# A change to a kernel

A Trainium2 kernel in raw Bass. Each change is traced through the code before it is run; then its result is given, and at the end why.

## The inputs

The reference program's inputs, by name, type and shape:

~~~text
x: float32 [4096, 128]
adj: int32 [4096, 4096]
L0_gnn_W_gcn: float32 [127, 127]
L0_gnn_W_att: float32 [128, 128]
L0_gnn_a_att: float32 [256, 1]
L0_ffn_Wg: float32 [128, 8]
L0_ffn_bg: float32 [8]
L0_ffn_W1: float32 [8, 128, 512]
L0_ffn_b1: float32 [8, 512]
L0_ffn_W2: float32 [8, 512, 128]
L0_ffn_b2: float32 [8, 128]
~~~

## The kernel

This version passes the check below. Parts that the changes do not touch are left out, as marked.

~~~python
from contextlib import ExitStack
import numpy as np
import concourse.bass as bass
from concourse import mybir
F32 = mybir.dt.float32
F32R = mybir.dt.float32r
BF16 = mybir.dt.bfloat16
I32 = mybir.dt.int32
U32 = mybir.dt.uint32
ALU = mybir.AluOpType
ACT = mybir.ActivationFunctionType
AX_X = mybir.AxisListType.X
P = 128
N = 4096
D = 128
NT = N // P
GB = 4
NB = NT // GB
DC = D - 1
G = D + 1
E = 8
H = 512
HK = H // P
TOP = 2
REGION = N + P
SLOTS = 72
SPARE = SLOTS - TOP * N // P
ROW = D + 2
LN_EPS = 1e-5
THETA_MIN = float(np.float32(1.0 + 1e-7))
CL = THETA_MIN ** 2 - 1.0
ROOT_CL = CL ** 0.5
NORM2_MIN = 1e-30
SPREAD_MAX = 50.0
LN_SCALE = 2.0 ** 36
HALF_LN_SCALE = 18.0 * float(np.log(2.0))
CH = NT // 4
FCH = 4
NP = 8
PJ = NT // NP
QW = GB * P
PW = PJ * QW
RAWS = 4
PIECES = NB * NP
AHEAD = NP + RAWS
ZERO_PIECES = NB - 1
PARTS = 2
PART = F32R
class Steps:
    def __init__(self, eng, sem, start=0):
        self.eng, self.sem, self.base, self.n = eng, sem, start, 0
    def value(self):
        return self.base + self.n
    def did(self, ins):
        ins.then_inc(self.sem, 1)
        self.n += 1
    def settle(self):
        self.eng.wait_ge(self.sem, self.base + self.n)
    def step(self, ins):
        self.did(ins)
        self.settle()
def gnn_moe_kernel(nc, x_rows, xT_in, adjT, wg_in, wgT_in, wa_in, waT_in, a2_in, gate_in, bg_in, w1_in, b1_in, w2_in, b2_in, out):
    disp = nc.dram_tensor("disp", [E * REGION + SPARE * P, ROW], F32).ap()
    unit = nc.dram_tensor("unit", [2 * ZERO_PIECES + 1, P, PW], I32).ap()
    planes = nc.dram_tensor("planes", [TOP * N + (E + SPARE) * P, D], F32).ap()
    with ExitStack() as ctx:
        def sb(name, shape, dt=F32):
            return ctx.enter_context(nc.sbuf_tensor(name, shape, dt))
        def sem(name):
            return ctx.enter_context(nc.semaphore(name))
        RAW, MASK, GS, SCR, XS = 0, 32768, 98304, 98304 + PARTS * NT * D * mybir.dt.size(PART), 0
        XS = SCR + 16640
        base = (nc.sbuf_base + 31) // 32 * 32
        arena = sb("arena", [P, (XS + NT * D * 4) // 4])
        def at(name, shape, dt, offset):
            return nc.alloc_sbuf_tensor_at(name, shape, dt, offset=base + offset)
        x = at("x", [P, NT, D], F32, XS)
        raw = at("raw", [P, RAWS, PW], I32, RAW)
        mask = at("mask", [P, NP, PW], PART, MASK)
        g = at("g", [P, PARTS, NT, D], PART, GS)
        xT = at("xT", [P, N], F32, GS)[:]
        gf = at("gf", [P, NT, D], F32, SCR)
# ... lines 83 to 100 left out
        grp = at("grp", [P, 5, P], F32, MASK + 16384)
        onesf, part_max, diag, row_max, h_sum = (grp[:, i, :] for i in range(5))
        gres = at("gres", [P, NT, D], F32, MASK + 32768)[:]
        unitz = at("unitz", [P, PW], I32, RAW)[:]
        unitd = at("unitd", [P, PJ, QW], I32, RAW + 8192)
        unitds = unitd[:].rearrange("p a i -> p (a i)")
        b1t = sb("b1t", [P, E * HK])
        b2b = sb("b2b", [P, E * D])
        spare = sb("spare", [P, SPARE, ROW])[:]
# ... lines 110 to 116 left out
        ident = sb("ident", [P, P])
# ... lines 118 to 128 left out
        nhalf = sb("nhalf", [P, 1])
# ... lines 130 to 137 left out
        vec = sb("vec", [P, 29, NT])
# ... lines 139 to 153 left out
        slot = sb("slot", [P, 2, TOP * GB], U32)
# ... lines 155 to 159 left out
        cnt = sb("cnt", [P, 5, E])
        cnti = sb("cnti", [P, 2, E], I32)
        yid = sb("yid", [P, 4], U32)
        carry = sb("carry", [P, 1])
        still = sb("still", [P, 6])
        cmpb = sb("cmpb", [P, SLOTS, E])[:]
        pad = sb("pad", [P, E, ROW])[:]
        ps = [ctx.enter_context(nc.psum_tensor(f"ps{i}", [P, 512], F32)) for i in range(8)]
# ... lines 168 to 170 left out
        s_adj = [sem(f"adj_in{i}") for i in range(RAWS)]
# ... lines 172 to 202 left out
        s_wr = sem("wide_rows_taken")
        s_wv = sem("wide_dve_steps")
        s_wu = sem("wide_identity")
        s_wk = sem("wide_first_masks")
        s_wuo = sem("wide_identity_out")
        s_ww = [sem(f"wide_window_in{k}") for k in range(RAWS)]
        s_gt = sem("g_tiles")
        s_gf = sem("g_full")
        s_gr = sem("g_rest")
        s_gp = [sem(f"g_part{k}") for k in range(PARTS)]
        s_mask = sem("mask_ready")
        s_at = sem("pieces_done")
        s_ev = sem("sums_evicted")
        s_po = sem("sums_turned")
        s_pf = sem("attention_taken")
# ... lines 218 to 271 left out
        block = ctx.enter_context(nc.Block())
        @block.sync
        def _(sp):
            def batch_rows(b, q):
                return adjT[bass.ds(GB * b, GB), :, PJ * P * q:PJ * P * (q + 1)].rearrange("k p n -> p k n")
            def piece(slot):
                return raw[:, slot, :].rearrange("p (k n) -> p k n", k=GB)
            sp.dma_start(waT[:], waT_in).then_inc(s_small, 16)
            sp.dma_start(a2[:], a2_in).then_inc(s_small, 16)
            sp.dma_start(wgT[0:DC, :], wgT_in).then_inc(s_small, 16)
            sp.dma_start(waq[0:DC, 0:D], wa_in).then_inc(s_small, 16)
            sp.dma_start(vraw[:, 0:DC], wg_in).then_inc(s_small, 16)
            for c in range(4):
                sp.dma_start(x[:, CH * c:CH * c + CH, :], x_rows[:, CH * c:CH * c + CH, :]).then_inc(s_x[c], 16)
                sp.dma_start(xT[:, 1024 * c:1024 * (c + 1)], xT_in[:, 1024 * c:1024 * (c + 1)]).then_inc(s_xT[c], 16)
            for n in range(RAWS):
                sp.dma_start(piece(n), batch_rows(0, n)).then_inc(s_adj[n], 16)
            sp.dma_start(gatew[:], gate_in).then_inc(s_gw, 16)
            sp.dma_start(bgb[:], bg_in.partition_broadcast(P)).then_inc(s_gw, 16)
            sp.dma_start(b1t[:], b1_in).then_inc(s_w, 16)
            sp.dma_start(b2b[:], b2_in.partition_broadcast(P)).then_inc(s_w, 16)
            for n in range(RAWS, AHEAD):
                sp.wait_ge(s_mask, n - RAWS + 1)
                sp.dma_start(piece(n % RAWS), batch_rows(n // NP, n % NP)).then_inc(s_adj[n % RAWS], 16)
            sp.wait_ge(s_flag, 1)
            wide = sp.value_load(flagi[0:1, 0:1], min_val=0, max_val=1)
            with sp.If(wide > 0):
                for k in range(RAWS):
                    sp.wait_ge(s_adj[k], 16 * (AHEAD // RAWS))
                with sp.Fori(0, NT) as t:
                    src = adjT[bass.ds(t, 1)].rearrange("a p n -> (a p) n")
                    sp.wait_ge(s_wr, t)
                    sp.dma_start(wide_adj, src).then_inc(s_wa, 16)
                sp.wait_ge(s_wu, 1)
                for n in range(2 * ZERO_PIECES + 1):
                    sp.dma_start(unit[n], unitds if n == ZERO_PIECES else unitz).then_inc(s_wuo, 16)
                sp.wait_ge(s_wuo, 16 * (2 * ZERO_PIECES + 1))
                for n in range(NP, AHEAD):
                    at_n = ZERO_PIECES + n // NP - n % NP
                    sp.dma_start(raw[:, n % RAWS, :], unit[at_n]).then_inc(s_ww[n % RAWS], 16)
                sp.wait_ge(s_wk, 1)
                for n in range(AHEAD, 2 * NP):
                    at_n = ZERO_PIECES + n // NP - n % NP
                    sp.wait_ge(s_mask, n - RAWS + 1)
                    sp.dma_start(raw[:, n % RAWS, :], unit[at_n]).then_inc(s_adj[n % RAWS], 16)
                with sp.Fori(2, NB) as b:
                    for q in range(NP):
                        src = unit[bass.ds(b + (ZERO_PIECES - q), 1)].rearrange("a p n -> (a p) n")
                        sp.wait_ge(s_mask, NP * b + (q - RAWS + 1))
                        sp.dma_start(raw[:, q % RAWS, :], src).then_inc(s_adj[q % RAWS], 16)
            with sp.Else():
                for n in range(AHEAD, 2 * NP):
                    sp.wait_ge(s_mask, n - RAWS + 1)
                    sp.dma_start(piece(n % RAWS), batch_rows(n // NP, n % NP)).then_inc(s_adj[n % RAWS], 16)
                with sp.Fori(2, NB) as b:
                    for q in range(NP):
                        src = batch_rows(b, q)
                        sp.wait_ge(s_mask, NP * b + (q - RAWS + 1))
                        sp.dma_start(piece(q % RAWS), src).then_inc(s_adj[q % RAWS], 16)
            sp.wait_ge(s_mask, PIECES - 2)
            sp.dma_start(w1, w1_in).then_inc(s_w, 16)
            sp.wait_ge(s_mask, PIECES)
            sp.dma_start(w2, w2_in).then_inc(s_w, 16)
            sp.wait_ge(s_pad, 1)
            for e in range(E):
                last = sp.value_load(padrow[0:1, e:e + 1], min_val=0, max_val=E * REGION - P)
                sp.dma_start(disp[bass.ds(last, P), :], pad[:, e, :]).then_inc(s_pd, 16)
            sp.wait_ge(s_spare, 16)
            sp.wait_ge(s_tab, 1)
            for i in range(2):
                sp.wait_ge(s_sc[i], 16 * TOP * GB * NB // 2)
            sp.wait_ge(s_pd, 16 * E)
            def load(s, j):
                rb = sp.value_load(tabi[0:1, 0, bass.ds(s, 1)], min_val=0, max_val=E * REGION + (SPARE - 1) * P)
                sp.dma_start(xs[:, j, :], disp[bass.ds(rb, P), :]).then_inc(s_xsw[j], 16)
            sp.wait_ge(s_at, PIECES)
            for s in range(8):
                load(s, s)
            with sp.Fori(1, SLOTS // 8) as o:
# ... lines 351 to 368 left out
        def _(pool):
            st = Steps(pool, s_pc)
            st.did(pool.memset(ident[:], 0.0))
            st.did(pool.memset(ones[:], 1.0))
            st.did(pool.memset(onesb[:], 1.0))
            st.did(pool.memset(nhalf[:], -HALF_LN_SCALE))
            st.did(pool.memset(hsum[:, D:G], float(N)))
            st.did(pool.memset(spare, 0.0))
            st.did(pool.memset(pad, 0.0))
            st.did(pool.iota(ia[:, 0:NT], pattern=[[P, NT]], base=0, channel_multiplier=1))
            st.settle()
            pool.affine_select(out=ident[:], in_=ident[:], compare_op=ALU.not_equal, fill=1.0,
                               base=0, pattern=[[-1, P]], channel_multiplier=1).then_inc(s_const, 1)
            st.did(pool.affine_select(out=ltri[:], in_=onesb[:], compare_op=ALU.is_gt, fill=0.0,
                                      base=0, pattern=[[1, P]], channel_multiplier=-1))
            st.did(pool.tensor_copy(tokid[:], ia[:, 0:NT]))
            st.settle()
            st.step(pool.iota(ia[:, 0:SLOTS], pattern=[[1, SLOTS]], base=0, channel_multiplier=0))
            st.did(pool.tensor_copy(slotno[:], ia[:, 0:SLOTS]))
            st.did(pool.tensor_copy(iota8[:], ia[:, 0:E]))
            st.settle()
            st.step(pool.iota(ia[:, 0:E], pattern=[[REGION, E]], base=0, channel_multiplier=0))
            st.did(pool.tensor_copy(region0[:], ia[:, 0:E]))
            st.did(pool.tensor_copy(run[:], ia[:, 0:E]))
            st.settle()
            st.step(pool.iota(ia[:, 0:SPARE], pattern=[[P, SPARE]], base=TOP * N + E * P, channel_multiplier=1))
            st.step(pool.tensor_copy(spare[:, :, D + 1], ia[:, 0:SPARE]))
            st.step(pool.iota(ia[:, 0:E], pattern=[[P, E]], base=TOP * N, channel_multiplier=1))
            pool.tensor_copy(pad[:, :, D + 1], ia[:, 0:E]).then_inc(s_const, 1)
            pool.wait_ge(s_const, 2)
            pool.dma_start(disp[E * REGION:, :].rearrange("(e p) r -> p e r", p=P), spare).then_inc(s_spare, 16)
            def pass_wait(i, done):
                pool.tensor_tensor(out=still[:, i:i + 1], in0=nhalf[:], in1=nhalf[:], op=ALU.add).then_inc(done, 1)
            with pool.Fori(0, NB // 2) as o:
                for par in range(2):
                    pool.wait_ge(s_sl, 2 * o + par + 1)
                    pass_wait(par, s_sp)
                    for c in range(TOP):
                        for k in range(GB):
                            i = c * GB + k
                            pool.indirect_dma_start(disp, bass.IndirectOffsetOnAxis(slot[:, par, i:i + 1], axis=0),
                                                    xrow[:, par, k, c, :], None).then_inc(s_sc[par], 16)
            with pool.Fori(0, SLOTS // 4) as o:
                for j in range(4):
                    s = 4 * o + j
                    pool.wait_ge(s_ys, s + 1)
                    pool.wait_ge(s_yi, s + 1)
                    pass_wait(2 + j, s_yp)
                    pool.indirect_dma_start(planes, bass.IndirectOffsetOnAxis(yid[:, j:j + 1], axis=0),
                                            ys[:, j, :], None).then_inc(s_yo[j], 16)
        @block.tensor
        def _(pe):
# ... lines 421 to 443 left out
            with pe.If(wide > 0):
# ... lines 445 to 448 left out
                with pe.Fori(0, NT) as t:
                    pe.wait_ge(s_wpm, t + 1)
                    pe.transpose(ps[0][:, 0:P], part_max, ident[:]).then_inc(s_wt, 1)
                    pe.wait_ge(s_wd, t + 1)
                    mmul(ps[1][:, 0:P], onesf, diag, start=True, stop=True).then_inc(s_wm, 1)
                    pe.wait_ge(s_wp, t + 2)
                    for j in range(NT):
                        m = mmul(ps[2][:, 0:D], ex_row[:, j * P:(j + 1) * P], gf[:, j, :], start=(j == 0), stop=(j == NT - 1))
                    m.then_inc(s_wo, 1)
            def attend_piece(b, q, par, parts=range(PARTS), wait_sums=True):
                pe.wait_ge(s_mask, NP * b + q + 1)
                if q == 0 and wait_sums:
                    pe.wait_ge(s_ev, b - 1)
                edges = mask[:, q, :].rearrange("p (k a i) -> p a k i", k=GB, a=PJ)
                for a in range(PJ):
                    for k in parts:
                        m = mmul(ps[par][:], g[:, k, PJ * q + a, :], edges[:, a],
                                 start=(q == 0 and a == 0 and k == 0), stop=(q == NP - 1 and a == PJ - 1 and k == PARTS - 1))
                if PARTS - 1 in parts:
                    m.then_inc(s_at, 1)
            def attend_first():
                for k in range(PARTS):
                    for q in range(NP):
                        if q % 2 == 0:
                            pe.wait_ge(s_gp[k], q // 2 + 1)
                        attend_piece(0, q, 0, (k,), False)
            def rows_of_sums(b, par):
                pe.wait_ge(s_ev, b + 1)
                if not (isinstance(b, int) and b < 1):
                    pe.wait_ge(s_pf, b)
                for k in range(GB):
                    m = mmul(ps[2 + k // 2][:, k % 2 * G:k % 2 * G + G], oT[:, par, k * P:(k + 1) * P], wpost[:],
                             start=True, stop=True)
                m.then_inc(s_po, 1)
            def sum_x():
                for t in range(NT):
                    m = mmul(ps[5][0:1, 0:D], vec[:, 15, t:t + 1], x[:, t, :], start=(t == 0), stop=(t == NT - 1))
                m.then_inc(s_u, 1)
            def spread_u():
                pe.wait_ge(s_ub, 1)
                mmul(ps[5][:, 128:256], ty[0:1, 1, :], ones[0:1, :], start=True, stop=True).then_inc(s_hp, 1)
# ... lines 490 to 492 left out
            def turn(b, par):
                pe.wait_ge(s_xl, b + 1)
                for k in range(GB):
                    m = pe.transpose(ps[4][:, k * P:(k + 1) * P], xrow[:, par, k, 0, 0:D], ident[:])
                m.then_inc(s_tt, 1)
            def gate(b):
                pe.wait_ge(s_ttc, b + 1)
                for k in range(GB):
                    m = mmul(ps[5][:, k * E:(k + 1) * E], xlT[:, k * P:(k + 1) * P], gatew[:], start=True, stop=True)
                m.then_inc(s_lg, 1)
            def places(b):
                pe.wait_ge(s_m, b + 1)
                for k in range(GB):
                    for i in range(k + 1):
                        mmul(ps[6][:, k * E:(k + 1) * E], (ltri if i == k else onesb)[:], both[:, i * E:(i + 1) * E],
                             start=(i == 0), stop=(i == k))
                for i in range(GB):
                    m = mmul(ps[6][:, GB * E:GB * E + E], onesb[:], both[:, i * E:(i + 1) * E],
                             start=(i == 0), stop=(i == GB - 1))
                m.then_inc(s_pr, 1)
            def batch(b, par, route=True):
                attend_piece(b, 0, par, wait_sums=not (isinstance(b, int) and b < 2))
                rows_of_sums(b - 1, 1 - par)
                if route:
                    turn(b - 3, 1 - par)
                attend_piece(b, 1, par)
                attend_piece(b, 2, par)
                if route:
                    gate(b - 3)
                attend_piece(b, 3, par)
                attend_piece(b, 4, par)
                attend_piece(b, 5, par)
                if route:
                    places(b - 3)
                attend_piece(b, 6, par)
                attend_piece(b, 7, par)
            attend_first()
            sum_x()
            spread_u()
# ... lines 532 to 588 left out
        def _(act):
            act.preload_act_table_set("natural_log_exp_and_others")
            st = Steps(act, s_as)
            def root(o, v):
                return ((o, v, ACT.Ln, dict(scale=LN_SCALE)), (o, o, ACT.Exp, dict(scale=0.5, bias=nhalf[:])))
            def functions(st, ready, n, done, *ops):
                act.wait_ge(ready, n)
                for i, (o, a, f, kw) in enumerate(ops):
                    ins = act.activation(o, a, f, **kw)
                    if i < len(ops) - 1:
                        st.step(ins)
                    else:
                        ins.then_inc(done, 1)
# ... lines 602 to 615 left out
            functions(st, s_va, 5, s_av, (vec[:, 20, :], vec[:, 9, :], ACT.Exp, {}))
            functions(st, s_va, 6, s_av, (vec[:, 14, :], vec[:, 14, :], ACT.Ln, {}))
            functions(st, s_va, 7, s_av, (vec[:, 23, :], vec[:, 22, :], ACT.Exp, dict(bias=mm[:, 6:7])))
            act.wait_ge(s_flag, 1)
            wide = act.value_load(flagi[0:1, 0:1], min_val=0, max_val=1)
            with act.If(wide > 0):
                with act.Fori(0, NT) as t:
                    act.wait_ge(s_wx, t + 1)
                    act.activation(ex_row, sc_row, ACT.Exp).then_inc(s_we, 1)
            for c in range(4):
                cs = slice(CH * c, CH * c + CH)
                act.wait_ge(s_gf, c + 1)
                act.activation(g[:, 0, cs, :], gf[:, cs, :], ACT.Copy).then_inc(s_gp[0], 1)
            def evict(b, par):
                act.wait_ge(s_at, NP * b + NP)
                act.activation(oT[:, par, :], ps[par][:], ACT.Copy).then_inc(s_ev, 1)
            def copy_turned(b):
                act.wait_ge(s_tt, b + 1)
                act.activation(xlT[:], ps[4][:], ACT.Copy).then_inc(s_ttc, 1)
            def gate_exp(b):
                act.wait_ge(s_dl, b + 1)
# ... lines 637 to 677 left out
            BAS, BCS = 10, 7
# ... lines 679 to 691 left out
            def batch(b, par, exp=True, route=True):
                lst, est = log_steps(b - 1), exp_steps(b - 2)
                evict(b - 1, 1 - par)
                if exp:
                    exp_norm(b - 2, est)
                if route:
                    copy_turned(b - 3)
                elu_exp(b - 1, 1 - par, lst)
                if exp:
                    square_x1(b - 2, par, est)
                square_y(b - 1)
                if route:
                    gate_exp(b - 3)
                log_roots(b - 1, lst)
                if exp:
                    deviation(b - 2, est)
                log_theta(b - 1)
                if exp:
                    normalise(b - 2, par)
                    assert est.n == BCS, est.n
                sigmoid(b - 1, 1 - par, lst)
                assert lst.n == BAS, lst.n
# ... lines 714 to 779 left out
        def _(v):
            st = Steps(v, s_vs)
            TT, TS, STT = v.tensor_tensor, v.tensor_scalar, v.scalar_tensor_tensor
# ... lines 783 to 802 left out
            def make_mask(b, q, first=False):
                v.wait_ge(s_adj[q % RAWS], 16 * (NP // RAWS) * b + 16 * (q // RAWS + 1))
                if not first:
                    v.wait_ge(s_at, NP * b + (q - NP + 1))
                TS(mask[:, q, :], raw[:, q % RAWS, :], 0, None, ALU.is_gt).then_inc(s_mask, 1)
            EV, OD = D // 2, DC - D // 2
            for c in range(4):
# ... lines 810 to 881 left out
            st.step(v.reduce_max(mm[0:2, 2:3], ps[4][0:2, 0:P], AX_X))
            TS(mm[0:2, 4:6], ident[0:2, 0:2], mm[0:2, 2:3], None, ALU.mult).then_inc(s_md, 1)
            make_mask(0, 5, True)
            v.wait_ge(s_mb, 2)
            TS(mm[:, 6:7], ps[4][:, 128:129], -1.0, None, ALU.mult).then_inc(s_va, 1)
            st.step(v.tensor_copy(mm[:, 7:8], ps[4][:, 129:130]))
            st.step(TT(mm[:, 7:8], mm[:, 7:8], mm[:, 6:7], ALU.subtract))
            TS(flagi[:], mm[:, 7:8], SPREAD_MAX, None, ALU.is_gt).then_inc(s_flag, 1)
            make_mask(0, 6, True)
            make_mask(0, 7, True)
            v.wait_ge(s_av, 7)
            st.step(TT(vec[:, 24, :], vec[:, 15, :], vec[:, 23, :], ALU.mult))
            st.step(TT(vec[:, 10, :], vec[:, 24, :], vec[:, 11, :], ALU.mult))
            def wide_softmax():
                st = Steps(v, s_wv)
                st.step(TT(vec[:, 28, :], vec[:, 15, :], vec[:, 11, :], ALU.mult))
                for t in range(NT):
                    st.did(TS(gf[:, t, :], x[:, t, :], vec[:, 15, t:t + 1], vec[:, 28, t:t + 1], ALU.mult, ALU.add))
                st.settle()
                st.did(TS(gf[:, :, 0], vec[:, 15, :], 0.0, 1.0, ALU.mult, ALU.add))
                st.step(v.tensor_scalar(vec[:, 22, :], vec[:, 22, :], ps[4][:, 129:130], 1.0, ALU.add, ALU.add))
                for k in range(RAWS):
                    v.wait_ge(s_adj[k], 16 * (AHEAD // RAWS))
                st.step(TS(onesf, ident[:], 0.0, 1.0, ALU.mult, ALU.add))
                v.tensor_copy(mm[:, 7:8], mm[:, 6:7]).then_inc(s_wp, 1)
                v.wait_ge(s_wo, 1)
                st.step(v.tensor_copy(tk[:, 0, 0:D], ps[3][:, 0:D]))
                logits = vec[:, 22, :].unsqueeze(2).to_broadcast([P, NT, P])
                scores = sc_row.rearrange("p (j i) -> p j i", i=P)
                with v.Fori(0, NT) as t:
                    loop = Steps(v, s_wv, st.n + WIDE * t)
                    v.wait_ge(s_wa, 16 * t + 16)
                    loop.step(TS(sc_row, wide_adj, 0, None, ALU.is_gt))
                    loop.step(TT(scores, scores, logits, ALU.mult))
                    v.reduce_max(part_max, sc_row.rearrange("p (j i) -> p i j", i=P), AX_X).then_inc(s_wpm, 1)
                    v.wait_ge(s_wt, t + 1)
                    loop.step(v.reduce_max(ta[:, 0, 0:1], ps[0][:, 0:P], AX_X))
                    TS(diag, ident[:], ta[:, 0, 0:1], None, ALU.mult).then_inc(s_wd, 1)
                    v.wait_ge(s_wm, t + 1)
                    loop.step(v.tensor_copy(row_max, ps[1][:, 0:P]))
                    loop.step(TT(scores, scores, row_max.unsqueeze(1).to_broadcast([P, NT, P]), ALU.subtract))
                    TS(sc_row, sc_row, 0.0, None, ALU.min).then_inc(s_wx, 1)
                    v.wait_ge(s_we, t + 1)
                    loop.step(TS(sc_row, wide_adj, 0, None, ALU.is_gt))
                    TT(ex_row, ex_row, sc_row, ALU.mult).then_inc(s_wp, 1)
                    v.wait_ge(s_wo, t + 2)
                    loop.step(v.tensor_copy(tk[:, 1, 0:D], ps[2][:, 0:D]))
                    loop.step(TS(ta[:, 0, 1:2], tk[:, 1, 0:1], 0.0, None, ALU.is_equal))
                    loop.step(STT(out=tk[:, 1, 0:D], in0=tk[:, 0, 0:D], scalar=ta[:, 0, 1:2], in1=tk[:, 1, 0:D],
                                  op0=ALU.mult, op1=ALU.add))
                    loop.step(v.reciprocal(ta[:, 0, 2:3], tk[:, 1, 0:1]))
                    TS(gres[:, bass.ds(t, 1), :], tk[:, 1:2, 0:D], ta[:, 0, 2:3], None, ALU.mult).then_inc(s_wr, 1)
                    assert loop.n <= WIDE
                v.wait_ge(s_wr, NT)
                end = Steps(v, s_wv, st.n + WIDE * NT)
                for t in range(NT):
                    v.tensor_copy(gf[:, t, :], gres[:, t, :]).then_inc(s_gt, 1)
                v.wait_ge(s_gt, NT)
                end.did(TS(vec[:, 23, :], vec[:, 23, :], 0.0, 1.0, ALU.mult, ALU.add))
                end.did(v.memset(unitz, 0))
                end.step(v.memset(unitds, 0))
                for a in range(PJ):
                    end.did(v.tensor_copy(unitd[:, a, a * P:(a + 1) * P], ident[:]))
                end.settle()
                end.did(TS(mask[:, 0, :], unitds, 0, None, ALU.is_gt))
                for q in range(1, NP):
                    end.did(TS(mask[:, q, :], unitz, 0, None, ALU.is_gt))
                v.wait_ge(s_wv, end.base + end.n)
                TS(carry[:], nhalf[:], 0.0, None, ALU.add).then_inc(s_wu, 1)
                for k in range(RAWS):
                    v.wait_ge(s_ww[k], 16)
                TS(carry[:], nhalf[:], 0.0, None, ALU.add).then_inc(s_wk, 1)
            WIDE = 10
            wide = v.value_load(flagi[0:1, 0:1], min_val=0, max_val=1)
            with v.If(wide > 0):
                wide_softmax()
            with v.Else():
                for t in range(NT):
                    TS(gf[:, t, :], x[:, t, :], vec[:, 24, t:t + 1], vec[:, 10, t:t + 1], ALU.mult, ALU.add).then_inc(s_gt, 1)
            for c in range(4):
                cs = slice(CH * c, CH * c + CH)
                v.wait_ge(s_gt, CH * c + CH)
                v.tensor_copy(gf[:, cs, 0], vec[:, 23, cs]).then_inc(s_gf, 1)
            for c in range(4):
                cs = slice(CH * c, CH * c + CH)
                v.wait_ge(s_gf, c + 1)
                v.wait_ge(s_gp[0], c + 1)
                TT(g[:, 1, cs, :], gf[:, cs, :], g[:, 0, cs, :], ALU.subtract).then_inc(s_gp[1], 1)
            def take(b):
                if not (isinstance(b, int) and b == 0):
                    v.wait_ge(s_e2, b)
                v.wait_ge(s_po, b + 1)
                v.tensor_copy(tk[:, 0:2, :].rearrange("p k g -> p (k g)"), ps[2][:, 0:2 * G]).then_inc(s_tk, 1)
                v.tensor_copy(tk[:, 2:4, :].rearrange("p k g -> p (k g)"), ps[3][:, 0:2 * G]).then_inc(s_pf, 1)
            def divide(b, st):
                v.wait_ge(s_tk, b + 1)
                v.wait_ge(s_pf, b + 1)
                st.step(TS(alone[:], tk[:, :, D:G], 0.0, None, ALU.is_equal))
                TS(carry[:], nhalf[:], 0.0, None, ALU.add)
                st.step(v.copy_predicated(tk[:], alone[:].to_broadcast([P, GB, G]),
                                          hsum[:].unsqueeze(1).to_broadcast([P, GB, G])))
                v.reciprocal(bv[:, 28, :], tk[:, :, D]).then_inc(s_e1, 1)
            def elu(b, par):
                v.wait_ge(s_e2, b + 1)
                STT(out=ty[:], in0=te[:, par], scalar=-1.0, in1=ta[:], op0=ALU.add, op1=ALU.add).then_inc(s_y1, 1)
# ... lines 987 to 1003 left out
            def exp_root(b, st):
                v.wait_ge(s_rc, 2 * b + 1)
                v.wait_ge(s_rca, 2 * b + 1)
                st.step(v.reciprocal(bt[:, 3, :], bv[:, 11, :]))
                st.step(STT(out=bt[:, 3, :], in0=bv[:, 10, :], scalar=0.5, in1=bt[:, 3, :], op0=ALU.mult, op1=ALU.mult))
                STT(out=bv[:, 11, :], in0=bv[:, 11, :], scalar=0.5, in1=bt[:, 3, :], op0=ALU.mult, op1=ALU.add).then_inc(s_rc, 1)
                v.wait_ge(s_rc, 2 * b + 2)
                st.step(v.reciprocal(bv[:, 15, :], bv[:, 11, :]))
            def residual(b, par, st):
                v.wait_ge(s_rca, 2 * b + 2)
                st.step(v.reciprocal(bv[:, 13, :], bv[:, 12, :]))
                st.step(TT(bv[:, 16, :], bv[:, 12, :], bv[:, 13, :], ALU.subtract))
                st.did(TT(bv[:, 14, :], bv[:, 12, :], bv[:, 13, :], ALU.add))
                st.step(STT(out=bv[:, 15, :], in0=bv[:, 16, :], scalar=0.5, in1=bv[:, 15, :], op0=ALU.mult, op1=ALU.mult))
                if not (isinstance(b, int) and b < 2):
                    v.wait_ge(s_xl, b - 1)
                for k in range(GB):
                    st.did(STT(out=x1[:, par, k:k + 1, 1:D], in0=te[:, par, k:k + 1, 1:D], scalar=bv[:, 15, k:k + 1],
                               in1=x[:, bass.ds(GB * b + k, 1), 1:D], op0=ALU.mult, op1=ALU.add))
                first = x[:, bass.ds(GB * b, GB), 0:1].rearrange("p t a -> p (t a)")
                STT(out=x1[:, par, :, 0], in0=bv[:, 14, :], scalar=0.5, in1=first, op0=ALU.mult, op1=ALU.add).then_inc(s_x1, 1)
# ... lines 1025 to 1035 left out
            def copy_turned(b):
                v.wait_ge(s_tt, b + 1)
                v.tensor_copy(xlT[:], ps[4][:]).then_inc(s_ttc, 1)
# ... lines 1039 to 1075 left out
            EA, EB, EC, CHO, PL = 2, 6, 15, 17, 4
            def elu_steps(b):
                return Steps(v, s_ea, EA * b)
# ... lines 1079 to 1086 left out
            def batch(b, par, exp=True, route=True):
                lst, est, cst = log_steps(b - 1), exp_steps(b - 2), choice_steps(b - 3)
                make_mask(b, 0)
                if exp:
                    exp_bound(b - 2)
                make_mask(b, 1)
                if exp:
                    exp_root(b - 2, est)
                take(b - 1)
                divide(b - 1, elu_steps(b - 1))
                make_mask(b, 2)
                make_mask(b, 3)
                if exp:
                    residual(b - 2, par, est)
                elu(b - 1, 1 - par)
                make_mask(b, 4)
                make_mask(b, 5)
                if route:
                    choice1(b - 3, 1 - par, cst)
                if exp:
                    variance(b - 2)
                log_bounds(b - 1, lst)
                if route:
                    choice2(b - 3, 1 - par, cst)
                if exp:
                    norm_scale(b - 2, par, est)
                log_roots(b - 1, lst)
                make_mask(b, 6)
                log_scale(b - 1)
                make_mask(b, 7)
                if route:
                    place(b - 3, 1 - par, place_steps(b - 3))
                assert lst.n == EB and (not exp or est.n == EC) and (not route or cst.n == CHO)
# ... lines 1120 to 1232 left out
def kernel(**inputs):
# ... lines 1234 to 1258 left out
    args = [nc.dram_tensor(f"in_{k}", v.shape, mybir.dt.from_np(v.dtype), kind="ExternalInput").ap() for k, v in arrays.items()]
    out = nc.dram_tensor("out", (N, D), F32, kind="ExternalOutput").ap()
# ... lines 1261 to 1264 left out
~~~

## The check

Each version is built for the chip and then run in the instruction-level simulator with its race detector on. The run must end, and the outputs must be finite and agree with the reference within bounds. A version can fail by a data race, a semaphore race, a deadlock, NaN or inf, wrong values, a read of memory that it has not written, or a refusal by the build. The simulator fills memory that was never written with NaN and refuses most reads of bytes that still belong to an earlier tile. The race detector takes semaphore waits and drains, with what follows from them, as order. Queue order serves between TensorE's matmuls and transposes, except in the row-tile case below; on another engine it does not order a compute instruction's write after an earlier compute instruction's read, whatever the distance. It also counts as data races, when nothing orders them, two engines on one PSUM bank and 32-partition quadrant, reads included; two matmuls from different row tiles of one tiling mode into one bank and quadrant; and two Pool instructions in which different Q7 cores both read or both write the same 16 partitions, the cores being counted from each operand's start partition. A wait on an engine's compute instruction covers its earlier compute instructions. Most reads of SBUF or PSUM bytes last written under another tensor's name are refused, padding included.

## Change 1, to the kernel above

~~~diff
--- before.py
+++ after.py
@@ -36,14 +36,17 @@
 HALF_LN_SCALE = 18.0 * float(np.log(2.0))
 CH = NT // 4
 FCH = 4
-NP = 8
-PJ = NT // NP
+HALF = NT // 2
+PW = HALF * P
+NP = 2 * GB
 QW = GB * P
-PW = PJ * QW
 RAWS = 4
 PIECES = NB * NP
-AHEAD = NP + RAWS
-ZERO_PIECES = NB - 1
+FIRST = 6
+AHEAD = FIRST + RAWS
+GCH = 4
+NGC = NT // GCH
+UNIT_AT = NT - 1
 PARTS = 2
 PART = F32R
 class Steps:
@@ -61,7 +64,7 @@
         self.settle()
 def gnn_moe_kernel(nc, x_rows, xT_in, adjT, wg_in, wgT_in, wa_in, waT_in, a2_in, gate_in, bg_in, w1_in, b1_in, w2_in, b2_in, out):
     disp = nc.dram_tensor("disp", [E * REGION + SPARE * P, ROW], F32).ap()
-    unit = nc.dram_tensor("unit", [2 * ZERO_PIECES + 1, P, PW], I32).ap()
+    unit = nc.dram_tensor("unit", [P, 2 * NT * P], I32).ap()
     planes = nc.dram_tensor("planes", [TOP * N + (E + SPARE) * P, D], F32).ap()
     with ExitStack() as ctx:
         def sb(name, shape, dt=F32):
@@ -101,9 +104,8 @@
         grp = at("grp", [P, 5, P], F32, MASK + 16384)
         onesf, part_max, diag, row_max, h_sum = (grp[:, i, :] for i in range(5))
         gres = at("gres", [P, NT, D], F32, MASK + 32768)[:]
-        unitz = at("unitz", [P, PW], I32, RAW)[:]
-        unitd = at("unitd", [P, PJ, QW], I32, RAW + 8192)
-        unitds = unitd[:].rearrange("p a i -> p (a i)")
+        unitz = at("unitz", [P, NT * P], I32, RAW)[:]
+        unitd = at("unitd", [P, P], I32, RAW + 16384)[:]
         b1t = sb("b1t", [P, E * HK])
         b2b = sb("b2b", [P, E * D])
         spare = sb("spare", [P, SPARE, ROW])[:]
@@ -160,7 +162,7 @@
         cnt = sb("cnt", [P, 5, E])
         cnti = sb("cnti", [P, 2, E], I32)
         yid = sb("yid", [P, 4], U32)
-        carry = sb("carry", [P, 1])
+        carry = sb("carry", [P, 3])
         still = sb("still", [P, 6])
         cmpb = sb("cmpb", [P, SLOTS, E])[:]
         pad = sb("pad", [P, E, ROW])[:]
@@ -205,13 +207,14 @@
         s_wu = sem("wide_identity")
         s_wk = sem("wide_first_masks")
         s_wuo = sem("wide_identity_out")
-        s_ww = [sem(f"wide_window_in{k}") for k in range(RAWS)]
-        s_gt = sem("g_tiles")
-        s_gf = sem("g_full")
-        s_gr = sem("g_rest")
+        s_ww = [sem(f"wide_window_in{k}") for k in range(AHEAD - NP)]
+        s_gt = sem("g_dve_tiles")
+        s_gu = sem("g_act_tiles")
+        s_gs = sem("g_scale_ready")
+        s_ge0 = sem("g_first_column")
         s_gp = [sem(f"g_part{k}") for k in range(PARTS)]
         s_mask = sem("mask_ready")
-        s_at = sem("pieces_done")
+        s_at = sem("halves_done")
         s_ev = sem("sums_evicted")
         s_po = sem("sums_turned")
         s_pf = sem("attention_taken")
@@ -272,10 +275,9 @@
         block = ctx.enter_context(nc.Block())
         @block.sync
         def _(sp):
-            def batch_rows(b, q):
-                return adjT[bass.ds(GB * b, GB), :, PJ * P * q:PJ * P * (q + 1)].rearrange("k p n -> p k n")
-            def piece(slot):
-                return raw[:, slot, :].rearrange("p (k n) -> p k n", k=GB)
+            def piece(n):
+                b, h, k = n // NP, n % NP // GB, n % GB
+                return adjT[GB * b + k, :, PW * h:PW * (h + 1)]
             sp.dma_start(waT[:], waT_in).then_inc(s_small, 16)
             sp.dma_start(a2[:], a2_in).then_inc(s_small, 16)
             sp.dma_start(wgT[0:DC, :], wgT_in).then_inc(s_small, 16)
@@ -285,49 +287,47 @@
                 sp.dma_start(x[:, CH * c:CH * c + CH, :], x_rows[:, CH * c:CH * c + CH, :]).then_inc(s_x[c], 16)
                 sp.dma_start(xT[:, 1024 * c:1024 * (c + 1)], xT_in[:, 1024 * c:1024 * (c + 1)]).then_inc(s_xT[c], 16)
             for n in range(RAWS):
-                sp.dma_start(piece(n), batch_rows(0, n)).then_inc(s_adj[n], 16)
+                sp.dma_start(raw[:, n, :], piece(n)).then_inc(s_adj[n], 16)
+            for n in range(RAWS, AHEAD):
+                sp.wait_ge(s_mask, n - RAWS + 1)
+                sp.dma_start(raw[:, n % RAWS, :], piece(n)).then_inc(s_adj[n % RAWS], 16)
             sp.dma_start(gatew[:], gate_in).then_inc(s_gw, 16)
             sp.dma_start(bgb[:], bg_in.partition_broadcast(P)).then_inc(s_gw, 16)
             sp.dma_start(b1t[:], b1_in).then_inc(s_w, 16)
             sp.dma_start(b2b[:], b2_in.partition_broadcast(P)).then_inc(s_w, 16)
-            for n in range(RAWS, AHEAD):
-                sp.wait_ge(s_mask, n - RAWS + 1)
-                sp.dma_start(piece(n % RAWS), batch_rows(n // NP, n % NP)).then_inc(s_adj[n % RAWS], 16)
             sp.wait_ge(s_flag, 1)
             wide = sp.value_load(flagi[0:1, 0:1], min_val=0, max_val=1)
             with sp.If(wide > 0):
                 for k in range(RAWS):
-                    sp.wait_ge(s_adj[k], 16 * (AHEAD // RAWS))
+                    sp.wait_ge(s_adj[k], 16 * len(range(k, AHEAD, RAWS)))
                 with sp.Fori(0, NT) as t:
                     src = adjT[bass.ds(t, 1)].rearrange("a p n -> (a p) n")
                     sp.wait_ge(s_wr, t)
                     sp.dma_start(wide_adj, src).then_inc(s_wa, 16)
+                def window(n):
+                    b, h, k = n // NP, n % NP // GB, n % GB
+                    first = UNIT_AT + HALF * h - (GB * b + k)
+                    return unit[:, first * P:first * P + PW]
                 sp.wait_ge(s_wu, 1)
-                for n in range(2 * ZERO_PIECES + 1):
-                    sp.dma_start(unit[n], unitds if n == ZERO_PIECES else unitz).then_inc(s_wuo, 16)
-                sp.wait_ge(s_wuo, 16 * (2 * ZERO_PIECES + 1))
-                for n in range(NP, AHEAD):
-                    at_n = ZERO_PIECES + n // NP - n % NP
-                    sp.dma_start(raw[:, n % RAWS, :], unit[at_n]).then_inc(s_ww[n % RAWS], 16)
+                sp.dma_start(unit[:, 0:UNIT_AT * P], unitz[:, 0:UNIT_AT * P]).then_inc(s_wuo, 16)
+                sp.dma_start(unit[:, UNIT_AT * P:NT * P], unitd).then_inc(s_wuo, 16)
+                sp.dma_start(unit[:, NT * P:2 * NT * P], unitz).then_inc(s_wuo, 16)
+                sp.wait_ge(s_wuo, 16 * 3)
+                for n in range(NP, NP + RAWS):
+                    sp.dma_start(raw[:, n % RAWS, :], window(n)).then_inc(s_ww[n - NP] if n < AHEAD else s_adj[n % RAWS], 16)
                 sp.wait_ge(s_wk, 1)
-                for n in range(AHEAD, 2 * NP):
-                    at_n = ZERO_PIECES + n // NP - n % NP
+                for n in range(NP + RAWS, PIECES):
                     sp.wait_ge(s_mask, n - RAWS + 1)
-                    sp.dma_start(raw[:, n % RAWS, :], unit[at_n]).then_inc(s_adj[n % RAWS], 16)
-                with sp.Fori(2, NB) as b:
-                    for q in range(NP):
-                        src = unit[bass.ds(b + (ZERO_PIECES - q), 1)].rearrange("a p n -> (a p) n")
-                        sp.wait_ge(s_mask, NP * b + (q - RAWS + 1))
-                        sp.dma_start(raw[:, q % RAWS, :], src).then_inc(s_adj[q % RAWS], 16)
+                    sp.dma_start(raw[:, n % RAWS, :], window(n)).then_inc(s_adj[n % RAWS], 16)
             with sp.Else():
                 for n in range(AHEAD, 2 * NP):
                     sp.wait_ge(s_mask, n - RAWS + 1)
-                    sp.dma_start(piece(n % RAWS), batch_rows(n // NP, n % NP)).then_inc(s_adj[n % RAWS], 16)
+                    sp.dma_start(raw[:, n % RAWS, :], piece(n)).then_inc(s_adj[n % RAWS], 16)
                 with sp.Fori(2, NB) as b:
                     for q in range(NP):
-                        src = batch_rows(b, q)
+                        src = adjT[bass.ds(GB * b + q % GB, 1), :, q // GB * PW:(q // GB + 1) * PW].rearrange("a p n -> (a p) n")
                         sp.wait_ge(s_mask, NP * b + (q - RAWS + 1))
-                        sp.dma_start(piece(q % RAWS), src).then_inc(s_adj[q % RAWS], 16)
+                        sp.dma_start(raw[:, q % RAWS, :], src).then_inc(s_adj[q % RAWS], 16)
             sp.wait_ge(s_mask, PIECES - 2)
             sp.dma_start(w1, w1_in).then_inc(s_w, 16)
             sp.wait_ge(s_mask, PIECES)
@@ -344,7 +344,7 @@
             def load(s, j):
                 rb = sp.value_load(tabi[0:1, 0, bass.ds(s, 1)], min_val=0, max_val=E * REGION + (SPARE - 1) * P)
                 sp.dma_start(xs[:, j, :], disp[bass.ds(rb, P), :]).then_inc(s_xsw[j], 16)
-            sp.wait_ge(s_at, PIECES)
+            sp.wait_ge(s_at, 2 * NB)
             for s in range(8):
                 load(s, s)
             with sp.Fori(1, SLOTS // 8) as o:
@@ -455,23 +455,29 @@
                     for j in range(NT):
                         m = mmul(ps[2][:, 0:D], ex_row[:, j * P:(j + 1) * P], gf[:, j, :], start=(j == 0), stop=(j == NT - 1))
                     m.then_inc(s_wo, 1)
-            def attend_piece(b, q, par, parts=range(PARTS), wait_sums=True):
-                pe.wait_ge(s_mask, NP * b + q + 1)
-                if q == 0 and wait_sums:
-                    pe.wait_ge(s_ev, b - 1)
-                edges = mask[:, q, :].rearrange("p (k a i) -> p a k i", k=GB, a=PJ)
-                for a in range(PJ):
-                    for k in parts:
-                        m = mmul(ps[par][:], g[:, k, PJ * q + a, :], edges[:, a],
-                                 start=(q == 0 and a == 0 and k == 0), stop=(q == NP - 1 and a == PJ - 1 and k == PARTS - 1))
-                if PARTS - 1 in parts:
+            def attend(b, h, par, first, last, wait_sums=False):
+                edges = mask[:, GB * h:GB * (h + 1), :].rearrange("p k (a i) -> p a k i", a=HALF)
+                if first == 0:
+                    pe.wait_ge(s_mask, NP * b + GB * (h + 1))
+                    if wait_sums:
+                        pe.wait_ge(s_ev, b - 1)
+                for a in range(first, last):
+                    for k in range(PARTS):
+                        m = mmul(ps[par][:], g[:, k, HALF * h + a, :], edges[:, a],
+                                 start=(h == 0 and a == 0 and k == 0), stop=(h == 1 and a == HALF - 1 and k == PARTS - 1))
+                if last == HALF:
                     m.then_inc(s_at, 1)
             def attend_first():
-                for k in range(PARTS):
-                    for q in range(NP):
-                        if q % 2 == 0:
-                            pe.wait_ge(s_gp[k], q // 2 + 1)
-                        attend_piece(0, q, 0, (k,), False)
+                for h in range(2):
+                    edges = mask[:, GB * h:GB * (h + 1), :].rearrange("p k (a i) -> p a k i", a=HALF)
+                    pe.wait_ge(s_mask, GB * (h + 1))
+                    for c in range(HALF // GCH):
+                        for k in range(PARTS):
+                            pe.wait_ge(s_gp[k], HALF // GCH * h + c + 1)
+                            for a in range(GCH * c, GCH * (c + 1)):
+                                m = mmul(ps[0][:], g[:, k, HALF * h + a, :], edges[:, a],
+                                         start=(h == 0 and a == 0 and k == 0), stop=(h == 1 and a == HALF - 1 and k == PARTS - 1))
+                    m.then_inc(s_at, 1)
             def rows_of_sums(b, par):
                 pe.wait_ge(s_ev, b + 1)
                 if not (isinstance(b, int) and b < 1):
@@ -511,21 +517,19 @@
                              start=(i == 0), stop=(i == GB - 1))
                 m.then_inc(s_pr, 1)
             def batch(b, par, route=True):
-                attend_piece(b, 0, par, wait_sums=not (isinstance(b, int) and b < 2))
+                Q = HALF // 4
+                attend(b, 0, par, 0, Q, wait_sums=not (isinstance(b, int) and b < 2))
                 rows_of_sums(b - 1, 1 - par)
                 if route:
                     turn(b - 3, 1 - par)
-                attend_piece(b, 1, par)
-                attend_piece(b, 2, par)
+                attend(b, 0, par, Q, 3 * Q)
                 if route:
                     gate(b - 3)
-                attend_piece(b, 3, par)
-                attend_piece(b, 4, par)
-                attend_piece(b, 5, par)
+                attend(b, 0, par, 3 * Q, HALF)
+                attend(b, 1, par, 0, 2 * Q)
                 if route:
                     places(b - 3)
-                attend_piece(b, 6, par)
-                attend_piece(b, 7, par)
+                attend(b, 1, par, 2 * Q, HALF)
             attend_first()
             sum_x()
             spread_u()
@@ -616,18 +620,32 @@
             functions(st, s_va, 5, s_av, (vec[:, 20, :], vec[:, 9, :], ACT.Exp, {}))
             functions(st, s_va, 6, s_av, (vec[:, 14, :], vec[:, 14, :], ACT.Ln, {}))
             functions(st, s_va, 7, s_av, (vec[:, 23, :], vec[:, 22, :], ACT.Exp, dict(bias=mm[:, 6:7])))
+            def split_g(source):
+                for c in range(NGC):
+                    cs = slice(GCH * c, GCH * (c + 1))
+                    if c % 2 == 0:
+                        if c + 1 < NGC:
+                            for t in range(GCH * (c + 1), GCH * (c + 2)):
+                                source(t).then_inc(s_gu, 1)
+                        act.wait_ge(s_ge0, 1)
+                        act.wait_ge(s_gt, GCH * (c // 2 + 1))
+                    else:
+                        act.wait_ge(s_gu, GCH * (c // 2 + 1))
+                    act.activation(g[:, 0, cs, :], gf[:, cs, :], ACT.Copy).then_inc(s_gp[0], 1)
             act.wait_ge(s_flag, 1)
             wide = act.value_load(flagi[0:1, 0:1], min_val=0, max_val=1)
             with act.If(wide > 0):
                 with act.Fori(0, NT) as t:
                     act.wait_ge(s_wx, t + 1)
                     act.activation(ex_row, sc_row, ACT.Exp).then_inc(s_we, 1)
-            for c in range(4):
-                cs = slice(CH * c, CH * c + CH)
-                act.wait_ge(s_gf, c + 1)
-                act.activation(g[:, 0, cs, :], gf[:, cs, :], ACT.Copy).then_inc(s_gp[0], 1)
+                act.wait_ge(s_wu, 1)
+                split_g(lambda t: act.activation(gf[:, t, 1:D], gf[:, t, 1:D], ACT.Copy))
+            with act.Else():
+                act.wait_ge(s_gs, 1)
+                split_g(lambda t: act.activation(gf[:, t, 1:D], x[:, t, 1:D], ACT.Identity,
+                                                 scale=vec[:, 24, t:t + 1], bias=vec[:, 10, t:t + 1]))
             def evict(b, par):
-                act.wait_ge(s_at, NP * b + NP)
+                act.wait_ge(s_at, 2 * b + 2)
                 act.activation(oT[:, par, :], ps[par][:], ACT.Copy).then_inc(s_ev, 1)
             def copy_turned(b):
                 act.wait_ge(s_tt, b + 1)
@@ -803,7 +821,7 @@
             def make_mask(b, q, first=False):
                 v.wait_ge(s_adj[q % RAWS], 16 * (NP // RAWS) * b + 16 * (q // RAWS + 1))
                 if not first:
-                    v.wait_ge(s_at, NP * b + (q - NP + 1))
+                    v.wait_ge(s_at, 2 * b + (q // GB - 1))
                 TS(mask[:, q, :], raw[:, q % RAWS, :], 0, None, ALU.is_gt).then_inc(s_mask, 1)
             EV, OD = D // 2, DC - D // 2
             for c in range(4):
@@ -887,11 +905,9 @@
             st.step(v.tensor_copy(mm[:, 7:8], ps[4][:, 129:130]))
             st.step(TT(mm[:, 7:8], mm[:, 7:8], mm[:, 6:7], ALU.subtract))
             TS(flagi[:], mm[:, 7:8], SPREAD_MAX, None, ALU.is_gt).then_inc(s_flag, 1)
-            make_mask(0, 6, True)
-            make_mask(0, 7, True)
             v.wait_ge(s_av, 7)
             st.step(TT(vec[:, 24, :], vec[:, 15, :], vec[:, 23, :], ALU.mult))
-            st.step(TT(vec[:, 10, :], vec[:, 24, :], vec[:, 11, :], ALU.mult))
+            TT(vec[:, 10, :], vec[:, 24, :], vec[:, 11, :], ALU.mult).then_inc(s_gs, 1)
             def wide_softmax():
                 st = Steps(v, s_wv)
                 st.step(TT(vec[:, 28, :], vec[:, 15, :], vec[:, 11, :], ALU.mult))
@@ -901,7 +917,7 @@
                 st.did(TS(gf[:, :, 0], vec[:, 15, :], 0.0, 1.0, ALU.mult, ALU.add))
                 st.step(v.tensor_scalar(vec[:, 22, :], vec[:, 22, :], ps[4][:, 129:130], 1.0, ALU.add, ALU.add))
                 for k in range(RAWS):
-                    v.wait_ge(s_adj[k], 16 * (AHEAD // RAWS))
+                    v.wait_ge(s_adj[k], 16 * len(range(k, AHEAD, RAWS)))
                 st.step(TS(onesf, ident[:], 0.0, 1.0, ALU.mult, ALU.add))
                 v.tensor_copy(mm[:, 7:8], mm[:, 6:7]).then_inc(s_wp, 1)
                 v.wait_ge(s_wo, 1)
@@ -935,38 +951,58 @@
                 v.wait_ge(s_wr, NT)
                 end = Steps(v, s_wv, st.n + WIDE * NT)
                 for t in range(NT):
-                    v.tensor_copy(gf[:, t, :], gres[:, t, :]).then_inc(s_gt, 1)
-                v.wait_ge(s_gt, NT)
+                    end.did(v.tensor_copy(gf[:, t, :], gres[:, t, :]))
                 end.did(TS(vec[:, 23, :], vec[:, 23, :], 0.0, 1.0, ALU.mult, ALU.add))
                 end.did(v.memset(unitz, 0))
-                end.step(v.memset(unitds, 0))
-                for a in range(PJ):
-                    end.did(v.tensor_copy(unitd[:, a, a * P:(a + 1) * P], ident[:]))
+                end.did(v.tensor_copy(unitd, ident[:]))
                 end.settle()
-                end.did(TS(mask[:, 0, :], unitds, 0, None, ALU.is_gt))
-                for q in range(1, NP):
-                    end.did(TS(mask[:, q, :], unitz, 0, None, ALU.is_gt))
-                v.wait_ge(s_wv, end.base + end.n)
-                TS(carry[:], nhalf[:], 0.0, None, ALU.add).then_inc(s_wu, 1)
-                for k in range(RAWS):
+                for q in range(NP):
+                    end.did(TS(mask[:, q, :], unitz[:, 0:PW], 0, None, ALU.is_gt))
+                end.settle()
+                for k in range(GB):
+                    end.did(TS(mask[:, k, k * P:(k + 1) * P], unitd, 0, None, ALU.is_gt))
+                end.settle()
+                TS(carry[:, 0:1], nhalf[:], 0.0, None, ALU.add).then_inc(s_wu, 1)
+                for k in range(AHEAD - NP):
                     v.wait_ge(s_ww[k], 16)
-                TS(carry[:], nhalf[:], 0.0, None, ALU.add).then_inc(s_wk, 1)
+                v.wait_ge(s_wuo, 16 * 3)
+                TS(carry[:, 0:1], nhalf[:], 0.0, None, ALU.add).then_inc(s_wk, 1)
+            def split_g(source, first_masks):
+                v.tensor_copy(gf[:, :, 0], vec[:, 23, :]).then_inc(s_ge0, 1)
+                def rows(c):
+                    for t in range(GCH * c, GCH * (c + 1)):
+                        source(t).then_inc(s_gt, 1)
+                def low(c):
+                    cs = slice(GCH * c, GCH * (c + 1))
+                    if c % 2 == 0:
+                        v.wait_ge(s_gt, GCH * (c // 2 + 1))
+                    else:
+                        v.wait_ge(s_gu, GCH * (c // 2 + 1))
+                    v.wait_ge(s_ge0, 1)
+                    v.wait_ge(s_gp[0], c + 1)
+                    TT(g[:, 1, cs, :], gf[:, cs, :], g[:, 0, cs, :], ALU.subtract).then_inc(s_gp[1], 1)
+                rows(0)
+                rows(2)
+                low(0)
+                rows(4)
+                low(1)
+                first_masks(6)
+                low(2)
+                rows(6)
+                low(3)
+                first_masks(7)
+                for c in range(4, NGC):
+                    low(c)
             WIDE = 10
             wide = v.value_load(flagi[0:1, 0:1], min_val=0, max_val=1)
             with v.If(wide > 0):
                 wide_softmax()
+                split_g(lambda t: v.tensor_copy(gf[:, t, 1:D], gf[:, t, 1:D]),
+                        lambda q: TS(carry[:, q - FIRST + 1:q - FIRST + 2], nhalf[:], 0.0, None, ALU.add).then_inc(s_mask, 1))
             with v.Else():
-                for t in range(NT):
-                    TS(gf[:, t, :], x[:, t, :], vec[:, 24, t:t + 1], vec[:, 10, t:t + 1], ALU.mult, ALU.add).then_inc(s_gt, 1)
-            for c in range(4):
-                cs = slice(CH * c, CH * c + CH)
-                v.wait_ge(s_gt, CH * c + CH)
-                v.tensor_copy(gf[:, cs, 0], vec[:, 23, cs]).then_inc(s_gf, 1)
-            for c in range(4):
-                cs = slice(CH * c, CH * c + CH)
-                v.wait_ge(s_gf, c + 1)
-                v.wait_ge(s_gp[0], c + 1)
-                TT(g[:, 1, cs, :], gf[:, cs, :], g[:, 0, cs, :], ALU.subtract).then_inc(s_gp[1], 1)
+                v.wait_ge(s_gs, 1)
+                split_g(lambda t: TS(gf[:, t, 1:D], x[:, t, 1:D], vec[:, 24, t:t + 1], vec[:, 10, t:t + 1], ALU.mult, ALU.add),
+                        lambda q: make_mask(0, q, True))
             def take(b):
                 if not (isinstance(b, int) and b == 0):
                     v.wait_ge(s_e2, b)
@@ -977,7 +1013,7 @@
                 v.wait_ge(s_tk, b + 1)
                 v.wait_ge(s_pf, b + 1)
                 st.step(TS(alone[:], tk[:, :, D:G], 0.0, None, ALU.is_equal))
-                TS(carry[:], nhalf[:], 0.0, None, ALU.add)
+                TS(carry[:, 0:1], nhalf[:], 0.0, None, ALU.add)
                 st.step(v.copy_predicated(tk[:], alone[:].to_broadcast([P, GB, G]),
                                           hsum[:].unsqueeze(1).to_broadcast([P, GB, G])))
                 v.reciprocal(bv[:, 28, :], tk[:, :, D]).then_inc(s_e1, 1)
@@ -1092,14 +1128,14 @@
                 make_mask(b, 1)
                 if exp:
                     exp_root(b - 2, est)
+                make_mask(b, 2)
+                make_mask(b, 3)
                 take(b - 1)
                 divide(b - 1, elu_steps(b - 1))
-                make_mask(b, 2)
-                make_mask(b, 3)
                 if exp:
                     residual(b - 2, par, est)
+                make_mask(b, 4)
                 elu(b - 1, 1 - par)
-                make_mask(b, 4)
                 make_mask(b, 5)
                 if route:
                     choice1(b - 3, 1 - par, cst)
~~~

### Trace

1. Hunks in order.
 - Constants: HALF=16, PW=2048, NP=8, FIRST=6, AHEAD=10, GCH=4, NGC=8, UNIT_AT=31, PIECES=64.
 - `unit` becomes [128, 8192]; `unitz` is [P,4096] at RAW, `unitd` [P,P] at RAW+16384; `carry` gets 3 columns.
 - Semaphores: two `s_ww`; `s_gu`, `s_gs`, `s_ge0` new; `s_gf`, `s_gr` gone; `s_at` counts halves.
 - SP: a piece is one target tile by half of the sources; gate/bias loads move behind piece 9; identity windows are new.
 - PE: `attend`, `attend_first`, `batch` regrouped.
 - ACT: `split_g` makes odd chunks, and `evict` waits on `2 * b + 2`.
 - DVE: `make_mask` wait, masks 6/7 moved into `split_g`, wide tail rewritten, batch order changed.

2. Layout. Old piece q held sources 4q..4q+3 for four targets. New mask slot q holds target q%4, half q//4. `mask[:, GB * h:GB * (h + 1), :]` viewed "p k (a i) -> p a k i" gives `edges[:, a]` = [128,4,128], dim 0 still the partition, k step 2048 elements. The weights are tile 16h+a, matching columns `PW * h` of adjT[4b+k]. Raw and mask sizes do not change. Closed.

3. Raw ring, narrow path. Pieces 4..9 wait s_mask ≥ 1..6, and DVE makes masks 0..5 before the flag, so SP reaches `wait_ge(s_flag, 1)`. Could the later gate and bias loads starve someone? Their buffers serve routing and the experts, after the masks in question; nothing printed before mask 5 waits on them. Piece 10 waits s_mask ≥ 7, supplied by `first_masks(6)`; piece 11 waits 8. Mask (0,6) waits s_adj[2] ≥ 32 (pieces 2, 6), and piece 10's increment can only follow it. Mask (1,0): s_adj[0] ≥ 48 (0, 4, 8). Mask (7,7): s_adj[3] ≥ 16·2·7+32 = 256, sixteen pieces. No two loads of one slot are in flight together.

4. `s_at`. `attend_first` increments once per half: 1, 2. `make_mask(b,q)` waits 2b-1 for q<4 (half 0 of b-1 finished) and 2b for q≥4. For b=1: 1 and 2; for b=7: 13 and 14. Evict(7) waits 16, as does SP before the xs loads. Mask overwrites are therefore ordered after their matmul reads. From batch 2 on, each new mask wait covers at least the PE work that the old one covered.

5. Accumulation. In `attend_first` the order is c, k, a; the only start is h=0,a=0,k=0 and the only stop h=1,a=15,k=1. Is the low part's first matmul an unwanted overwrite? The PSUM page of the Trainium skill says a matmul without `first_mm` adds where the bit is set; k=0 has already set those columns. In `batch` the ranges 0–4, 4–12, 12–16, 0–8, 8–16 cover each tile once. Interleaved groups use banks 2 to 6, so the clear of ps[par] does not touch them.

6. Chunk counts. DVE makes c=0,2,4,6: s_gt 4, 8, 12, 16, each equal to `GCH * (c // 2 + 1)`. ACT makes c=1,3,5,7: s_gu 4..16. DVE runs rows 0,2, low 0, rows 4, low 1, mask 6, low 2, rows 6. ACT chunk 6 needs rows 6; rows 6 needs only s_gp[0] ≥ 3, from chunk 2 with s_gt 8. No cycle. Low 3 needs chunk 3, whose rows ACT issued at c=2.

7. Reads in that split. Does an odd chunk read column 0 too early? ACT passed `wait_ge(s_ge0, 1)` at c=0. ACT writes columns 1:D while DVE writes column 0: different bytes. The passing `residual` likewise writes x1 1:D and 0 with no wait between. ACT reads vec 24 and 10 after s_gs, whose instruction follows the settled vec 24. DVE waits s_gs before its own gf writes, and s_gs follows s_av ≥ 7, so earlier ACT scratch reads are covered transitively. The outer `st` loses one count, and its increment is lost alike.

8. ACT operand legality. `ACT.Identity` takes [P,1] scale and bias. The ScalarE page of the Trainium skill lists identity among the functions present in every table set. The single-rounding affine differs from DVE's by rounding only.

9. Wide tail. `s_wr >= NT` clears the loop's readers. The gf copies read gres in mask slots 4,5; `end.settle()` comes before any mask write, closing that write-after-read. Zero masks settle, then the diagonal at mask k, columns kP, is block a=k, right for batch 0. ACT starts after s_wu; the in-place copies follow settled gf writes. PE's `s_mask` ≥ 4 is already met at 6, which looks like a stale pass. The next line waits s_gp[0], which ACT gives only after s_wu, after the masks. Closed.

10. Windows. `first` = 31+16h-(4b+k): largest 47, end 47·128+2048 = 8064 ≤ 8192; smallest 0. Identity falls at a = 4b+k-16h, correct. The three stores fill all 64 blocks, and SP waits 48 before reading. Windows 8,9 go to s_ww, because s_adj[0], s_adj[1] already hold 48; 10,11 raise s_adj[2], s_adj[3] from 32 to 48, exactly what masks (1,2),(1,3) need. Window 12 waits s_mask ≥ 9 and gives s_adj[0] 64 = mask (1,4)'s wait. `first_masks` supplies s_mask 7, 8 through carry columns 1, 2.

11. Batch order. PE `attend(b,0)` needs s_mask 8b+4 before `rows_of_sums(b-1)`; DVE's `take(b-1)` waits on that. Is it a deadlock? Masks 2 and 3 now precede take, and need only 2b-1. PE half 1 needs 8b+8 before `places(b-3)`; DVE's `place`, shown after mask 7, is its natural consumer. ACT's printed steps need turn and gate, both earlier on PE. choice2, log_bounds, log_roots and norm_scale are left out, so their waits cannot be checked. PE's writes to banks 4 to 6 follow s_mask 8b+4, which covers all of DVE's batch b-1. `residual` after `divide` shares no bytes in the printed lines; `elu` after mask 4 waits s_e2.

12. SP tail and space: s_mask 62 frees raw slots 0,1 as before, 64 frees the rest. Growth is 8 bytes, and the semaphore count falls.

13. No fault was reached. The riskiest access is PE's first read of masks 0–3 in the wide path, closed by `act.wait_ge(s_wu, 1)` through s_gp; next is the concurrent gf fill, closed by s_ge0, s_gt and s_gu. The forecast is a pass, with the left-out helper waits as the remaining doubt.

Verdict before the run: it passes the check (chance of passing: 83 in 100).

### Result

The version passed the check. It also gave the right result on a Trainium2 chip.

## Why change 1 passed

A near version deadlocked:

~~~text
DeadlockException: Deadlock detected!
simulate(): machine quiescent with 55 timeline(s) still parked — deadlock:
  core 0 I-1235: parked on SemWait { wait: SyncWait { sync_type: semaphore, id: 159, ant_name: Some("mask_ready"), wait_mode: sem_ge_imm, wait_value: Some(12), wait_reg: None }, receive_overhead_ns: 29 }
  core 0 I-2415: parked on SemWait { wait: SyncWait { sync_type: semaphore, id: 165, ant_name: Some("elu_operand"), wait_mode: sem_ge_imm, wait_value: Some(1), wait_reg: None }, receive_overhead_ns: 8 }
~~~

From that version to this one (the hunks that bear on the fault; 10 others are left out):

~~~diff
--- before.py
+++ after.py
@@ -1126,12 +1129,12 @@
                 if exp:
                     exp_root(b - 2, est)
+                make_mask(b, 2)
+                make_mask(b, 3)
                 take(b - 1)
                 divide(b - 1, elu_steps(b - 1))
-                make_mask(b, 2)
-                make_mask(b, 3)
                 if exp:
                     residual(b - 2, par, est)
+                make_mask(b, 4)
                 elu(b - 1, 1 - par)
-                make_mask(b, 4)
                 make_mask(b, 5)
                 if route:
~~~

The place that could break is the loop between PE and DVE in each batch. PE's `attend(b, 0, ...)` now takes a whole half, so it waits `s_mask` at `NP * b + GB * (h + 1)`. For b = 1 that is 12, and `rows_of_sums(b - 1)`, which raises `s_po`, comes after it. DVE's `take(b - 1)` waits `s_po` at b. The version that passed calls `make_mask(b, 2)` and `make_mask(b, 3)` before `take(b - 1)`. They wait `s_at` at 2b - 1, which is 1 for b = 1 and comes from `attend_first`, so `s_mask` reaches 12 without `take`.

The near version put both masks after `take` and `divide`. `s_mask` stopped at 8 + 2 = 10, PE waited for 12, and `take(0)` waited for an `s_po` that only PE gives. The message prints the `mask_ready` wait at 12. The `elu_operand` wait at 1 is likely ACT behind `divide`; DVE's own wait is not printed, so the DVE side follows from the code.

The kernel before the change had the same DVE order, but its PE waited only for mask 9 before `rows_of_sums`. The rule comes from the code: a wait must not need a step that its own engine's later work enables. The near version on a chip: not run.

The trace in hindsight. The forecast was right. Step 11 decided it: it set PE's wait of 8b+4 against `take(b-1)` and closed it with masks 2 and 3 placed ahead, needing only 2b-1. One figure in step 10 is loose: `first` is 47, with its end at 8064, only for piece 4, which SP never loads as a window. The windows start at piece 8, so the largest `first` is 43 and the furthest end is 7552, and the bound of 8192 holds all the more. The other recounts agree: `s_adj[3]` reaches 256 at mask (7,7), and the 64 blocks are all stored. Step 11 left the waits in choice2, log_bounds, log_roots and norm_scale open, and step 7 leaned partly on `residual`; the simulator run settles the first for its inputs.

To carry over. When a consumer's waits are merged into coarser ones, as here from one mask to four, recount which producer steps must precede each wait, and check that none of them sits behind something the consumer signals only after that wait.
